# A change to a kernel

A Trainium2 kernel in raw Bass. Each change is traced through the code before it is run; then its result is given, and at the end why.

## The inputs

The reference program's inputs, by name, type and shape:

~~~text
L0_attn_x: float32 [1, 4096, 256]
L0_attn_ln_w: float32 [256]
L0_attn_ln_b: float32 [256]
L0_attn_W_in: float32 [256, 768]
L0_attn_conv_w: float32 [384, 3]
L0_attn_A: float32 [16, 16]
L0_attn_Bm: float32 [16, 384]
L0_attn_Cm: float32 [384, 16]
L0_attn_W_out: float32 [384, 256]
L0_ffn_sim_matrix: float32 [256, 16]
L0_ffn_gates: float32 [16]
L0_ffn_q_proj: float32 [16, 256, 128]
L0_ffn_k_proj: float32 [16, 256, 128]
L0_ffn_v_proj: float32 [16, 256, 128]
L0_ffn_o_proj: float32 [16, 128, 256]
L0_c: float32 [1, 256]
L0_wmod: float32 [256, 1536]
~~~

## The kernel

This version passes the check below. Parts that the changes do not touch are left out, as marked.

~~~python
from contextlib import ExitStack
import concourse.bass as bass
from concourse import mybir
F32 = mybir.dt.float32
F32R = mybir.dt.float32r
ALU = mybir.AluOpType
ACT = mybir.ActivationFunctionType
AX_X = mybir.AxisListType.X
def adaln_block_kernel(nc, x, ln_w, ln_b, w_in, conv_w, a_mat, a_mat_t, bm_t, cm_t, w_out,
                       sim, gates, q_proj, k_proj, v_proj, o_proj, cond, wmod, out):
    P = 128
    N, C = x.shape
    KC = C // P
    INNER = w_in.shape[1] // 2
    FI = INNER // P
    S = a_mat.shape[0]
    TAPS = conv_w.shape[1]
    E, _, H = q_proj.shape
    BT = 512
    TT = BT // P
    NB = N // BT
# ... lines 22 to 27 left out
    GT = BT * S // P
    SCAN = BT.bit_length() - 1
# ... lines 30 to 37 left out
    def upto(i, p, per, k=0):
        return i * (2 * per) + (p * per + k)
    def wait(eng, sem, value):
        if not isinstance(value, int) or value > 0:
            eng.wait_ge(sem, value)
    class Link:
        def __init__(self, eng, sem, per):
            self.eng, self.sem, self.per, self.n, self.base = eng, sem, per, 0, 0
        def block(self, i, p):
            assert self.n in (0, self.per), (self.sem, self.n)
            self.n, self.base = 0, upto(i, p, self.per)
        def done(self, ins):
            ins.then_inc(self.sem, 1)
            self.n += 1
        def wait(self):
            self.eng.wait_ge(self.sem, self.base + self.n)
# ... lines 54 to 64 left out
    with ExitStack() as whole:
# ... lines 66 to 69 left out
        def sem(name):
            return whole.enter_context(nc.semaphore(name))
# ... lines 72 to 75 left out
        modv = sb("modv", [P, 6, C])
# ... lines 77 to 79 left out
        ps = whole.enter_context(nc.psum_tensor("ps", [P, 8, 512], F32))
        memory = sb("memory", [P, 11 * C * TT + 768])
# ... lines 82 to 99 left out
        xt = carve([TT, C])
        hb = carve([TT, C])
        sg = carve([FI, BT])
        n2 = carve([TT, C], at=2 * X2_COLS)
        ht = carve([KC, BT], at=3 * X2_COLS)
        h2 = carve([TT, C])
        x2 = carve([TT, C])
        gy = carve([FI, BT])
        h2t = carve([KC, BT])
        wmod_at = taken[0]
        data = carve([FI, BT + TAPS - 1])
        cv = carve([FI, BT])
        wmod_ld = carve([KC, 6 * C], at=wmod_at)
# ... lines 113 to 116 left out
        powers_t = carve([2, P], at=6 * X2_COLS + FI * BT)
# ... lines 118 to 135 left out
        powers = sb("powers", [P, SCAN, pad + P])
# ... lines 137 to 144 left out
        wout = sb("wout", [P, FI, C])
# ... lines 146 to 151 left out
        cw = sb("cw", [P, FI, TAPS])
        bmt = sb("bmt", [P, FI, S])
        bst = sb("bst", [P, 3, TT, 6])
        mv = sb("mv", [P, 3, TT, 2])
        var_eps = sb("var_eps", [P, 3, TT])
        rs = sb("rs", [P, 3, TT])
# ... lines 158 to 160 left out
        carry = sb("carry", [P, 1])
# ... lines 162 to 188 left out
        pool_const = sem("pool_const")
        sig_ready = sem("sig_ready")
        win_hi_ready = sem("win_hi_ready")
# ... lines 192 to 197 stand in the diff
        parts_ready = sem("parts_ready")
        colnorm_mm = sem("colnorm_mm")
        col_ss = sem("col_ss")
# ... lines 201 to 204 left out
        mv_ready = sem("mv_ready")
# ... lines 206 to 208 left out
        ht_ready = sem("ht_ready")
        ht_lo_ready = sem("ht_lo_ready")
        proj_mm = sem("proj_mm")
        proj_evac = sem("proj_evac")
        conv_link = sem("conv_link")
# ... lines 214 to 216 left out
        u_ready = sem("u_ready")
        r_ready = sem("r_ready")
# ... lines 219 to 234 left out
        x2_ready = sem("x2_ready")
        h2_ready = sem("h2_ready")
        pool_b = sem("pool_b")
        mv2_ready = sem("mv2_ready")
        rs2_ready = sem("rs2_ready")
        sumsq_ready = sem("sumsq_ready")
        inv_norm_ready = sem("inv_norm_ready")
        h2_transposed = sem("h2_transposed")
# ... lines 243 to 260 left out
        max_red = sem("max_red")
        h_scaled = sem("h_scaled")
        win_free = sem("win_free")
# ... lines 264 to 278 stand in the diff
        def apart(eng):
            eng.sem_inc(carriers, 1)
        def pw_m(k, shift=0):
            return powers[:, k, pad - S * shift:pad - S * shift + P]
        with nc.Block() as block:
            @block.sync
            def _(sp):
                xv = tok_view(x)
                sp.dma_start(xt, xv[:, 0:TT, :]).then_inc(x_in, 16)
                cm_rows = [(cm_ld[n * S:(n + 1) * S, :], cm_t) for n in range(3)]
                params = [
# ... lines 290 to 295 left out
                    (sig_gates[:], gates.rearrange("(a e) -> a e", a=1).to_broadcast([P, E])),
                    (cw[:], conv_w.rearrange("(f p) j -> p f j", p=P)),
                    (bmt[:], bm_t.rearrange("(f p) s -> p f s", p=P)),
                    (wout[:], w_out.rearrange("(f p) n -> p f n", p=P)),
                ] + cm_rows
                assert len(params) == N_PARAMS
                for dst, src in params:
                    sp.dma_start(dst, src).then_inc(params_in, 16)
# ... lines 304 to 330 left out
                def x2_store(i, p):
                    sp.wait_ge(x2_ready, upto(i, p, 1, 1))
                    sp.dma_start(tok_view(x2_dram)[:, tiles(i, p, 0, TT), :], x2).then_inc(x2_out, 16)
                def x_load(i, p):
                    sp.wait_ge(r_ready, upto(i, p, 1, 0))
                    sp.dma_start(xt, xv[:, tiles(i, p, 0, TT), :]).then_inc(x_in, 16)
# ... lines 337 to 351 left out
                def slot(i, p, ahead):
                    if ahead >= 2:
                        x_load(i + 1, p)
                    if ahead >= 1:
                        states_round(*following(i, p))
                        x2_store(*following(i, p))
                    if ahead >= 2:
                        scan_load(i + 1, p)
                    if ahead == 0:
                        for g in range(NB):
                            if g == 0:
# ... lines 363 to 367 left out
                                sp.wait_ge(u_ready, NB)
# ... lines 369 to 384 left out
            def _(pool):
# ... lines 386 to 399 left out
                link_a, link_b = Link(pool, pool_a, POOL_A), Link(pool, pool_b, POOL_B)
                def inv_std(i, p, n):
                    pool.wait_ge(mv_ready, upto(i, p, 2, n + 1))
                    link_a.done(nc.gpsimd.tensor_tensor(var_eps[:, n], mv[:, n, :, 1], eps[:], ALU.add))
                    link_a.wait()
                    nc.gpsimd.tensor_tensor(rs[:, n], var_eps[:, n], minus_half[:], ALU.pow).then_inc(rs_ready, 1)
# ... lines 406 to 409 left out
                def low_hidden(i, p):
                    pool.wait_ge(ht_ready, upto(i, p, 1, 1))
                    nc.gpsimd.tensor_tensor(xt_lo[1 - p], ht, xt_hi[1 - p].bitcast(F32), ALU.subtract
                                            ).then_inc(ht_lo_ready, 1)
                def second_norm(i, p):
                    link_b.block(i, p)
                    pool.wait_ge(mv2_ready, upto(i, p, 1, 1))
                    link_b.done(nc.gpsimd.tensor_tensor(var_eps[:, 2], mv[:, 2, :, 1], eps[:], ALU.add))
                    link_b.wait()
                    nc.gpsimd.tensor_tensor(rs[:, 2], var_eps[:, 2], minus_half[:], ALU.pow).then_inc(rs2_ready, 1)
                def residual(i, p):
                    pool.wait_ge(n2_ready, upto(i, p, 1, 1))
                    ga = modv[:, 2:3, :].to_broadcast([P, TT, C])
                    nc.gpsimd.tensor_tensor(hb, hb, ga, ALU.mult).then_inc(h_scaled, 1)
                    wait(pool, x2_out, upto(i, p, 16, 0))
                    wait(pool, h2_ready, upto(i, p, 1, 0))
                    pool.wait_ge(h_scaled, upto(i, p, 1, 1))
                    nc.gpsimd.tensor_tensor(x2, xt, hb, ALU.add).then_inc(r_ready, 1)
                def conv_out(i, p):
                    pool.wait_ge(csig_ready, upto(i, p, 1, 1))
                    nc.gpsimd.tensor_tensor(sg, sg, cv, ALU.mult).then_inc(u_ready, 1)
                def row_norms(i, p):
                    pool.wait_ge(sumsq_ready, upto(i, p, 1, 1))
                    wait(pool, w_ready, upto(i, p, 1, 0))
                    apart(pool)
                    link_b.done(nc.gpsimd.tensor_scalar(sumsq[:], sumsq[:], 1e-24, None, ALU.max))
# ... lines 436 to 439 left out
                    nc.gpsimd.tensor_tensor(xt_lo[p], h2t, xt_hi[p].bitcast(F32), ALU.subtract
                                            ).then_inc(xlo_ready, 1)
                first_norms(0, 0)
                low_hidden(0, 0)
                pool.wait_ge(win_free, 1)
                residual(0, 0)
                conv_out(0, 0)
# ... lines 447 to 455 stand in the diff
                        residual(*a)
                pieces(2, (0, 0), (0, 1))
                def slot(i, p, ahead):
                    if ahead:
                        pieces(ahead, following(i, p), (i + 1, p))
                slots(pool, slot)
            @block.scalar
            def _(act):
# ... lines 464 to 466 left out
                nc.scalar.copy(win_hi, win).then_inc(win_hi_ready, 1)
                nc.scalar.copy(cm_parts[:], cm_ld).then_inc(cm_hi_ready, 1)
                act.wait_ge(pool_const, 1)
                nc.scalar.copy(ones_r[:], ones_f[0:1, :])
                def split_w(e0, e1):
                    for e in range(e0, e1):
                        act.wait_ge(w_in_sem[e % 2], 16 * 3 * (e // 2 + 1))
                        nc.scalar.copy(w_hi[:, :, e], wst[:, e % 2]).then_inc(w_hi_ready, 1)
                def hidden(i, p):
                    act.wait_ge(n2_transposed, upto(i, p, 1, 1))
                    wait(act, moe_mm, upto(i, p, STEPS, -2 * STEPS))
                    for k in range(KC):
                        nc.scalar.activation(ht[:, k], ps[:, X1 + k, :], ACT.Identity,
                                             bias=lnb[:, k:k + 1], scale=lnw[:, k:k + 1])
                        ins = nc.scalar.activation(xt_hi[1 - p][:, k], ps[:, X1 + k, :], ACT.Identity,
                                                   bias=lnb[:, k:k + 1], scale=lnw[:, k:k + 1])
# ... lines 483 to 488 stand in the diff
                            "p (f j) -> p f j", f=FI), 0.0)
                    else:
                        nc.scalar.copy(data[:, :, 0:TAPS - 1], data[:, :, BT:BT + TAPS - 1]).then_inc(halo_ready, 1)
                        act.wait_ge(halo_ready, upto(i, p, 1, 0))
                    for f in range(2 * FI):
# ... lines 494 to 500 stand in the diff
                            nc.scalar.activation(gy[:, f - FI], src, ACT.Sigmoid).then_inc(proj_evac, 1)
                def conv_sigmoid(i, p):
# ... lines 503 to 505 left out
                    nc.scalar.activation(sg, cv, ACT.Sigmoid).then_inc(csig_ready, 1)
                def bu_store(i, p):
                    act.wait_ge(bu_mm, upto(i, p, 1, 1))
                    wait(act, bu_out, upto(i, p, 16, 0))
                    nc.scalar.copy(bu[:], ps[0:S, X1, :]).then_inc(bu_ready, 1)
# ... lines 511 to 513 left out
                def row_squares(i, p):
                    act.wait_ge(h2_ready, upto(i, p, 1, 1))
                    wait(act, inv_norm_ready, upto(i, p, 1, 0))
                    wait(act, logits_mm, upto(i, p, 1, 0))
                    for t in range(TT):
                        ins = nc.scalar.activation(h2t[:, t // 2, (t % 2) * C:(t % 2 + 1) * C], h2[:, t], ACT.Square,
                                                   accum_out=sumsq[:, t:t + 1])
                    ins.then_inc(sumsq_ready, 1)
                def x_parts(i, p):
                    act.wait_ge(h2_transposed, upto(i, p, 1, 1))
                    act.wait_ge(sumsq_ready, upto(i, p, 1, 1))
                    src = ps[:, X1:X1 + 2, :]
                    nc.scalar.copy(h2t, src)
                    wait(act, moe_mm, upto(i, p, STEPS, -STEPS))
                    if not (isinstance(i, int) and 2 * i + p == NB - 1):
                        act.wait_ge(proj_mm, upto(i, p, 2 * FI, 4 * FI))
                    nc.scalar.copy(xt_hi[p], src).then_inc(h2t_ready, 1)
# ... lines 531 to 533 left out
                def evacuate(i, p, t):
                    act.wait_ge(qk_mm, upto(i, p, TT, t + 1))
                    wait(act, qk_out[t % 2], upto(i, p, 16 * TT // 2, 16 * (t // 2)))
                    nc.scalar.copy(qk_st[:, t % 2], ps[:, QK_BANK, 0:2 * P].rearrange("p (a n) -> p a n", a=2)
# ... lines 538 to 544 left out
                hidden(0, 0)
                project_out(0, 0, first=True)
                conv_sigmoid(0, 0)
# ... lines 548 to 559 stand in the diff
                        bu_store(*a)
                    exp(*c)
                    tile(2)
                    tile(3)
                pieces(2, (0, 0), (0, 1), lambda t: split_w(4 + 3 * t, 7 + 3 * t))
                def slot(i, p, ahead):
                    if ahead:
                        pieces(ahead, following(i, p), (i + 1, p), lambda t: evacuate(i, p, t))
                    else:
                        act.wait_ge(q_in, 16)
                        act.wait_ge(moe_mm, (NB - 1) * STEPS)
                        nc.scalar.copy(q_hi[:, 0], q_st[:, 0]).then_inc(q_hi_ready, 1)
                        for t in range(TT):
                            for g in (2 * t, 2 * t + 1):
                                if g < NB - 1:
                                    act.wait_ge(kv_in[g], 32)
                                    nc.scalar.copy(k_hi[:, g * BT:(g + 1) * BT], k_t[:, g * BT:(g + 1) * BT]
# ... lines 577 to 583 left out
            def _(dve):
                pre = Link(dve, pre_dve, 0)
                dve.wait_ge(params_in, 16 * N_PARAMS)
                dve.wait_ge(sig_ready, 1)
                pre.done(nc.vector.tensor_tensor(c_sig[:], c_sig[:], c_col[:], ALU.mult))
                pre.wait()
                for k in range(KC):
                    ins = nc.vector.tensor_copy(c_bc[:, k, :], c_sig[:, k:k + 1].to_broadcast([P, P]))
                pre.done(ins)
                pre.done(nc.vector.tensor_tensor(sim_sq[:], simt, simt, ALU.mult))
                dve.wait_ge(a_in, 16 * 2 * NB)
                dve.wait_ge(pool_const, 2)
                for blk in (powers[:, 0, pad:], powers_t[:, 0]):
                    ins = nc.vector.tensor_tensor(blk, blk, ident[:], ALU.add)
# ... lines 598 to 600 left out
                nc.vector.tensor_copy(modv[:, 0], mod_ps[:, 0])
                nc.vector.tensor_scalar(modv[:, 1], mod_ps[:, 1], 1.0, None, ALU.add)
                nc.vector.tensor_copy(modv[:, 3], mod_ps[:, 3])
                nc.vector.tensor_scalar(modv[:, 4], mod_ps[:, 4], 1.0, None, ALU.add)
                for n, g in enumerate((2, 5)):
                    nc.vector.tensor_copy(modv[:, g], mod_ps[:, g])
                    ins = nc.vector.tensor_scalar(g_tmp[:, n], mod_ps[:, g], 0.0, 2.0, ALU.is_ge, ALU.mult)
                pre.done(ins)
                pre.wait()
                for n, g in enumerate((2, 5)):
                    nc.vector.scalar_tensor_tensor(out=modv[:, g], in0=modv[:, g], scalar=-1.0,
                                                   in1=modv[:, g], op0=ALU.mult, op1=ALU.max)
                    ins = nc.vector.tensor_scalar(g_tmp[:, n], g_tmp[:, n], -1.0, None, ALU.add)
                pre.done(ins)
                pre.wait()
                for n, g in enumerate((2, 5)):
                    ins = nc.vector.scalar_tensor_tensor(out=modv[:, g], in0=modv[:, g], scalar=0.25,
                                                         in1=g_tmp[:, n], op0=ALU.max, op1=ALU.mult)
# ... lines 619 to 622 left out
                nc.vector.tensor_tensor(win_lo, win, win_hi.bitcast(F32), ALU.subtract).then_inc(win_free, 1)
                dve.wait_ge(cm_hi_ready, 1)
                third = slice(2 * S, 3 * S)
                nc.vector.tensor_tensor(cm_parts[third, :], cm_ld[third, :], cm_parts[third, :].bitcast(F32),
# ... lines 627 to 633 stand in the diff
                        dve.wait_ge(w_hi_ready, e + 1)
                        tt(w_lo[:, :, e], wst[:, e % 2], w_hi[:, :, e].bitcast(F32), ALU.subtract
                           ).then_inc(w_lo_ready, 1)
                def stats(src, n, chain):
                    for t in range(TT):
                        ins = nc.vector.bn_stats(bst[:, n, t], src[:, t])
                    chain.done(ins)
                    chain.wait()
                    apart(dve)
                    for t in range(TT):
                        ins = nc.vector.bn_aggr(mv[:, n, t], bst[:, n, t])
                    return ins
                def normalize(dst, src, n):
# ... lines 647 to 654 stand in the diff
                        dve.wait_ge(x_in, upto(i, p, 16, 16))
# ... lines 656 to 670 stand in the diff
                        wait(dve, bu_mm, upto(i, p, 1, 0))
                        dve.wait_ge(rs_ready, upto(i, p, 2, 2))
                        normalize(n2, hb, 1).then_inc(n2_ready, 1)
                def conv_piece(j, i, p):
# ... lines 675 to 691 stand in the diff
                def carry_in(i, p):
                    dve.wait_ge(scan_in, upto(i, p, 16, 16))
                    dve.wait_ge(carry_mm, upto(i, p, 1, 0))
                    tt(scan_s[0][0:S, 0:1], scan_s[0][0:S, 0:1], ps[0:S, X0, P:P + 1], ALU.add
                       ).then_inc(carry_added, 1)
                def scan_step(k, i, p):
                    if k == 0 and isinstance(i, int) and i == 0 and p == 0:
                        dve.wait_ge(scan_in, 16)
                    dve.wait_ge(scan_mm, upto(i, p, SCAN, k + 1))
                    tt(scan_s[(k + 1) % 2][:], scan_s[k % 2][:], ps[:, X0, (k % 2) * GT:(k % 2 + 1) * GT], ALU.add
                       ).then_inc(scan_add, 1)
                def state_parts(i, p):
                    dve.wait_ge(scan_add, upto(i, p, SCAN, SCAN))
                    wait(dve, st_out, upto(i, p, 32, 0))
                    nc.vector.tensor_copy(s_parts[:, 0], scan_s[SCAN % 2][:]).then_inc(s_hi_ready, 1)
                    dve.wait_ge(s_hi_ready, upto(i, p, 1, 1))
                    tt(s_parts[:, 1], scan_s[SCAN % 2][:], s_parts[:, 0].bitcast(F32), ALU.subtract
                       ).then_inc(s_parts_ready, 1)
                def gate_times_y(i, p):
                    dve.wait_ge(y_mm, upto(i, p, 1, 1))
                    dve.wait_ge(proj_evac, upto(i, p, 2 * FI, 2 * FI))
                    tt(gy, gy, ps[:, X0:X0 + FI, :], ALU.mult).then_inc(gy_ready, 1)
                def op(ins):
                    more.done(ins)
                out_ps = ps[:, X0:X0 + 2, :].rearrange("p b (t c) -> p (b t) c", c=C)
                def x2_piece(n, i, p):
# ... lines 718 to 750 stand in the diff
                    link = more
                    if n == 0:
                        dve.wait_ge(logits_mm, upto(i, p, 1, 1))
                        dve.wait_ge(inv_norm_ready, upto(i, p, 1, 1))
                        op(tt(lg[:], ps[:, X0, 0:TT * E].rearrange("p (t e) -> p t e", e=E),
                              wide(inv_norm[:].rearrange("p (t a) -> p t a", a=1)), ALU.mult))
                        link.wait()
                        op(tt(lg[:], lg[:], wide(sig_gates[:].rearrange("p (a e) -> p a e", a=1)), ALU.subtract))
                    elif n == 1:
                        link.wait()
                        ts(gated[:], lg[:], 0.0, None, ALU.max)
                        ts(hard[:], lg[:], 0.0, None, ALU.is_gt)
                        op(tr(top[:], lg[:], AX_X, ALU.max))
                        link.wait()
                        op(tr(g_max[:], gated[:], AX_X, ALU.max))
                    elif n == 2:
                        link.wait()
                        tt(shifted[:], gated[:], wide(g_max[:]), ALU.subtract).then_inc(shifted_ready, 1)
                        ts(inactive[:], g_max[:], 0.0, None, ALU.is_le)
                        op(tt(pick[:], lg[:], wide(top[:]), ALU.is_equal))
                        link.wait()
                        op(tt(pick[:], pick[:], rank[:], ALU.mult))
                    elif n == 3:
                        link.wait()
                        op(tr(top[:], pick[:], AX_X, ALU.max))
                        link.wait()
                        op(tt(first_hot[:], rank[:], wide(top[:]), ALU.is_equal))
                    elif n == 4:
                        link.wait()
                        op(nc.vector.scalar_tensor_tensor(out=lg_rest[:], in0=first_hot[:], scalar=-1e30,
                                                          in1=lg[:], op0=ALU.mult, op1=ALU.add))
                        link.wait()
                        op(tr(top[:], lg_rest[:], AX_X, ALU.max))
                    elif n == 5:
                        link.wait()
                        op(tt(pick[:], lg_rest[:], wide(top[:]), ALU.is_equal))
                        link.wait()
                        op(tt(pick[:], pick[:], rank[:], ALU.mult))
                    elif n == 6:
                        link.wait()
                        op(tr(top[:], pick[:], AX_X, ALU.max))
                        link.wait()
                        op(tt(pick[:], rank[:], wide(top[:]), ALU.is_equal))
                    elif n == 7:
                        link.wait()
                        op(tt(pick[:], pick[:], first_hot[:], ALU.add))
                        link.wait()
                        op(tt(pick[:], pick[:], wide(inactive[:]), ALU.mult))
                        link.wait()
                        op(tt(pick[:], pick[:], hard[:], ALU.add))
                    elif n == 8:
                        dve.wait_ge(exp_ready, upto(i, p, 1, 1))
                        link.wait()
                        op(tt(pick[:], pick[:], shifted[:], ALU.mult))
                        link.wait()
                        op(tr(w_sum[:], pick[:], AX_X, ALU.add))
                    elif n == 9:
                        link.wait()
                        op(nc.vector.reciprocal(w_sum[:], w_sum[:]))
                        link.wait()
                        op(tt(w_cur[:, p], pick[:], wide(w_sum[:]), ALU.mult))
# ... lines 812 to 818 stand in the diff
                    elif kind == "conv" and ahead >= 2:
                        conv_piece(n, *a)
                    elif kind == "carry":
                        carry_in(*c)
                    elif kind == "gate":
                        gate_times_y(*c)
                    elif kind == "x2":
                        x2_piece(n, *c)
                    elif kind == "route":
                        route_piece(n, *c)
                def max_piece(n):
# ... lines 830 to 837 stand in the diff
                ins.then_inc(sn_ready, 1)
                for k in range(1, SCAN):
                    dve.wait_ge(pow_mm, k)
# ... lines 841 to 847 stand in the diff
                norm_piece(1, 0, 1)
# ... lines 849 to 865 stand in the diff
                split_w(10, E)
                def slot(i, p, ahead):
                    c, a = following(i, p), (i + 1, p)
                    dve.wait_ge(w_ready, upto(i, p, 1, 1))
                    for s in range(STEPS):
                        t, e = divmod(s, E)
                        dve.wait_ge(moe_mm, upto(i, p, STEPS, s + 1))
                        src, w, dst = ps[:, s % MOE_BANKS, 0:H3], w_cur[:, p, t, e:e + 1], acc[:, t % 2]
                        if e == 0:
                            wait(dve, qk_mm, upto(i, p, TT, t - 1))
                            wait(dve, v_out[t % 2], upto(i, p, 16 * TT // 2, 16 * (t // 2)))
                            ts(dst, src, w, None, ALU.mult).then_inc(moe_acc, 1)
                        else:
                            dve.wait_ge(moe_acc, upto(i, p, STEPS, s))
                            nc.vector.scalar_tensor_tensor(out=dst, in0=src, scalar=w, in1=dst,
                                                           op0=ALU.mult, op1=ALU.add).then_inc(moe_acc, 1)
                        if ahead:
# ... lines 883 to 892 stand in the diff
                            max_piece((s - MAX_FROM) // 2)
                slots(dve, slot)
            @block.tensor
            def _(pe):
# ... lines 897 to 904 left out
                    ins = nc.tensor.matmul(ps[:, QK_BANK, 0:E], ones_f[:], sim_sq[:, k, :],
                                           start=(k == 0), stop=(k == KC - 1))
# ... lines 907 to 913 stand in the diff
                                                      n2[:, t, k * P:(k + 1) * P], ident[:])
                    ins.then_inc(n2_transposed, 1)
# ... lines 916 to 921 stand in the diff
                        for n, (a, b) in enumerate(((win_hi, xt_hi), (win_hi, xt_lo), (win_lo, xt_hi))):
                            ins = nc.tensor.matmul(ps[:, X0 + (f + 2) % 3, :], a[:, k, cols], b[1 - p][:, k, :],
                                                   start=(k == 0 and n == 0), stop=(k == KC - 1 and n == 2))
                    ins.then_inc(proj_mm, 1)
                def input_term(i, p):
                    pe.wait_ge(u_ready, upto(i, p, 1, 1))
                    pe.wait_ge(proj_evac, upto(i, p, 2 * FI, 2 * FI))
                    wait(pe, h2t_ready, upto(i, p, 1, 0))
                    for f in range(FI):
                        ins = nc.tensor.matmul(ps[0:S, X1, :], bmt[:, f, :], sg[:, f, :],
                                               start=(f == 0), stop=(f == FI - 1))
                    ins.then_inc(bu_mm, 1)
                def carry_piece(i, p):
                    pe.wait_ge(w_ready, upto(i, p, 1, 0))
                    pe.wait_ge(s_parts_ready, upto(i, p, 1, 0))
                    nc.tensor.matmul(ps[0:S, X0, P:P + 1], powers[:, 0, pad + P - S:pad + P],
                                     scan_s[SCAN % 2][:, GT - 1:GT], start=True, stop=True).then_inc(carry_mm, 1)
                def scan_piece(k, i, p, first=False):
                    d = 1 << k
                    if k:
                        pe.wait_ge(scan_add, upto(i, p, SCAN, k))
                    elif first:
                        pe.wait_ge(scan_in, 16)
                    else:
                        pe.wait_ge(carry_added, upto(i, p, 1, 0))
                    src, dst = scan_s[k % 2], ps[:, X0, (k % 2) * GT:(k % 2 + 1) * GT]
                    if d < GT:
                        nc.tensor.matmul(dst[:, d:GT], pw_m(k), src[:, 0:GT - d], start=True, stop=True)
                        ins = nc.tensor.matmul(dst[:, 0:d], pw_m(k, 1), src[:, GT - d:GT], start=True, stop=True)
# ... lines 951 to 959 stand in the diff
                    ins.then_inc(y_mm, 1)
                def out_piece(i, p):
                    pe.wait_ge(gy_ready, upto(i, p, 1, 1))
                    for t in range(TT):
                        dst = ps[:, X0 + t // 2, (t % 2) * C:(t % 2 + 1) * C]
                        for f in range(FI):
                            ins = nc.tensor.matmul(dst, gy[:, f, t * P:(t + 1) * P], wout[:, f, :],
                                                   start=(f == 0), stop=(f == FI - 1))
                    ins.then_inc(out_mm, 1)
                def h2_transposes(i, p):
                    pe.wait_ge(h2_ready, upto(i, p, 1, 1))
                    if not (isinstance(i, int) and 2 * i + p == NB - 1):
                        pe.wait_ge(proj_evac, upto(i, p, 2 * FI, 4 * FI))
                    for k in range(KC):
                        for t in range(TT):
                            ins = nc.tensor.transpose(ps[:, X1 + k, t * P:(t + 1) * P],
                                                      h2[:, t, k * P:(k + 1) * P], ident[:])
                    ins.then_inc(h2_transposed, 1)
# ... lines 978 to 999 left out
                n2_transposes(0, 0)
                pe.wait_ge(win_free, 1)
                for f in range(2 * FI):
                    project(f, 0, 0)
                pe.wait_ge(col_ss, 1)
                for k in range(1, SCAN):
# ... lines 1006 to 1009 left out
                input_term(0, 0)
                pe.wait_ge(pow_ready, SCAN)
# ... lines 1012 to 1021 stand in the diff
                pe.wait_ge(sn_ready, 1)
                logits_piece(0, 0)
                input_term(0, 1)
                pe.wait_ge(w_lo_ready, E)
                def slot(i, p, ahead):
                    c, a = following(i, p), (i + 1, p)
                    pe.wait_ge(xlo_ready, upto(i, p, 1, 1))
                    for s in range(STEPS):
# ... lines 1030 to 1036 left out
                                    w_part[:, k, e].rearrange("p t h -> p (t h)"),
                                    start=(k == 0 and n == 0), stop=(k == KC - 1 and n == 2))
                        ins.then_inc(moe_mm, 1)
# ... lines 1040 to 1051 stand in the diff
                                h2_transposes(*c)
                            if s == PE_LOGITS:
                                logits_piece(*c)
                        if ahead >= 2:
                            if s == PE_TRANSPOSE_N2:
                                n2_transposes(*a)
                            if PE_PROJECT <= s < PE_PROJECT + 2 * FI:
                                project(s - PE_PROJECT, *a)
                            if s == PE_BU:
                                input_term(*a)
                        if not ahead and s >= MAX_FROM and (s - MAX_FROM) % 2 == 0 and (s - MAX_FROM) // 2 < MAX_EARLY:
# ... lines 1063 to 1071 left out
        o_hi = sb("o_hi", [P, E, C], F32R)
        o_lo = sb("o_lo", [P, E, C], F32R)
        o_stage = k_t.rearrange("p (e c) -> p e c", e=E)
        PB = 3
# ... lines 1076 to 1084 left out
        y = carve([2, C], at=2 * N + 4 * BT)
        yo = carve([2, C], at=2 * N + 4 * BT + 2 * C)
        x2b = sb("x2b", [P, TT, C])
# ... lines 1088 to 1114 left out
        S_BANK, MAX_BANK, O_BANK, Y_BANK, NEG_BANK = 0, 2, 3, 5, 7
# ... lines 1116 to 1131 left out
        with nc.Block() as block:
# ... lines 1133 to 1151 left out
            def _(pool):
                def finish_tile(i, p, t):
                    pool.wait_ge(y_acc, upto(i, p, TT * E, (t + 1) * E))
                    wait(pool, out_done[t % 2], upto(i, p, 16 * TT // 2, 16 * (t // 2)))
                    nc.gpsimd.tensor_tensor(yo[:, t % 2], y[:, t % 2], modv[:, 5], ALU.mult).then_inc(yo_scaled, 1)
# ... lines 1157 to 1159 left out
                    nc.gpsimd.tensor_tensor(yo[:, t % 2], yo[:, t % 2], x2b[:, t], ALU.add).then_inc(yo_ready, 1)
                def body(i, p, first, last):
# ... lines 1162 to 1180 left out
            def _(act):
# ... lines 1182 to 1184 left out
                def split_q(i, p):
                    act.wait_ge(q_in, upto(i, p, 16, 16))
                    nc.scalar.copy(q_hi[:, p], q_st[:, p]).then_inc(q_hi_ready, 1)
                def split_v(g):
                    act.wait_ge(kv_in[g], 32)
                    nc.scalar.copy(v_hi[:, g * TT:(g + 1) * TT], v_all[:, g * TT:(g + 1) * TT]).then_inc(v_hi_ready, 1)
                def max_row(i, p):
                    act.wait_ge(neg_mm, upto(i, p, 1, 1))
                    nc.scalar.copy(neg_row[:, p], ps[0:1, NEG_BANK, :]).then_inc(neg_row_ready, 1)
                def start():
                    last_keys = slice(N - BT, N)
                    act.wait_ge(kv_in[NB - 1], 32)
                    nc.scalar.copy(k_hi[:, last_keys], k_t[:, last_keys]).then_inc(k_hi_ready, 1)
# ... lines 1198 to 1201 left out
                def body(i, p, first, last):
                    more = not last and not (isinstance(i, int) and i == NB // 2 - 1)
                    for j in range(NT):
# ... lines 1205 to 1210 left out
                        if first and O_FROM <= j < O_FROM + E // 2:
                            pair = slice(2 * (j - O_FROM), 2 * (j - O_FROM) + 2)
                            nc.scalar.copy(o_hi[:, pair], o_stage[:, pair]).then_inc(o_hi_ready, 1)
# ... lines 1214 to 1226 left out
                    nc.scalar.copy(ot_hi[:, p], ps[:, O_BANK + p, :]).then_inc(ot_hi_ready, 1)
# ... lines 1228 to 1231 left out
            def _(dve):
# ... lines 1233 to 1270 left out
                def low_part(i, p, j):
                    dve.wait_ge(p_hi_ready, upto(i, p, NT, j + 1))
                    wait(dve, pv_mm, upto(i, p, NT, j - PB + 1))
                    nc.vector.tensor_tensor(p_lo[:, j % PB], pf[:, j % PB], p_hi[:, j % PB].bitcast(F32),
                                            ALU.subtract).then_inc(p_lo_ready, 1)
                def accumulate(i, p, j):
                    t, pair = divmod(j, PAIRS)
                    dve.wait_ge(o_mm, upto(i, p, NT, j + 1))
                    for n in range(2):
                        e = 2 * pair + n
                        src, w = ps[:, Y_BANK + j % 2, n * C:(n + 1) * C], w_out_s[:, p, t, e:e + 1]
                        if e == 0:
                            wait(dve, yo_ready, upto(i, p, TT, t - 1))
                            nc.vector.tensor_scalar(y[:, t % 2], src, w, None, ALU.mult).then_inc(y_acc, 1)
                        else:
                            dve.wait_ge(y_acc, upto(i, p, TT * E, t * E + e))
                            nc.vector.scalar_tensor_tensor(out=y[:, t % 2], in0=src, scalar=w, in1=y[:, t % 2],
                                                           op0=ALU.mult, op1=ALU.add).then_inc(y_acc, 1)
                def body(i, p, first, last):
# ... lines 1290 to 1305 left out
                    nc.vector.tensor_tensor(w_out_s[:, p], w_all[:, tiles(i, p, 0, TT), :],
                                            inv_sum[:].to_broadcast([P, TT, E]), ALU.mult).then_inc(w_out_ready, 1)
                    dve.wait_ge(ot_hi_ready, upto(i, p, 1, 1))
                    nc.vector.tensor_tensor(ot_lo[:, p], ps[:, O_BANK + p, :], ot_hi[:, p].bitcast(F32),
                                            ALU.subtract).then_inc(ot_lo_ready, 1)
# ... lines 1311 to 1318 left out
            def _(pe):
# ... lines 1320 to 1333 left out
                def scores(i, p, j):
# ... lines 1335 to 1338 left out
                    keys, dst = slice(j * P, (j + 1) * P), ps[:, S_BANK + j % 2, :]
# ... lines 1340 to 1342 left out
                    nc.tensor.matmul(dst, ones_r[:], neg_row[:, p], start=False, stop=True).then_inc(s_mm, 1)
                def values(i, p, j):
# ... lines 1345 to 1347 left out
                    dst, buf = ps[:, O_BANK + p, :], j % PB
                    nc.tensor.matmul(dst, v_hi[:, j], p_hi[:, buf], start=(j == 0), stop=False)
                    nc.tensor.matmul(dst, v_lo[:, j], p_hi[:, buf], start=False, stop=False)
                    nc.tensor.matmul(dst, v_hi[:, j], p_lo[:, buf], start=False, stop=(j == NT - 1)).then_inc(pv_mm, 1)
                def project(i, p, j):
# ... lines 1353 to 1357 left out
                    rows, dst = slice(t * P, (t + 1) * P), ps[:, Y_BANK + j % 2, :]
# ... lines 1359 to 1421 left out
~~~

## The check

Each version is built for the chip and then run in the instruction-level simulator with its race detector on. The run must end, and the outputs must be finite and agree with the reference within bounds. A version can fail by a data race, a semaphore race, a deadlock, NaN or inf, wrong values, a read of memory that it has not written, or a refusal by the build. The simulator fills memory that was never written with NaN and refuses most reads of bytes that still belong to an earlier tile. The race detector takes semaphore waits and drains, with what follows from them, as order. Queue order serves between TensorE's matmuls and transposes, except in the row-tile case below; on another engine it does not order a compute instruction's write after an earlier compute instruction's read, whatever the distance. It also counts as data races, when nothing orders them, two engines on one PSUM bank and 32-partition quadrant, reads included; two matmuls from different row tiles of one tiling mode into one bank and quadrant; and two Pool instructions in which different Q7 cores both read or both write the same 16 partitions, the cores being counted from each operand's start partition. A wait on an engine's compute instruction covers its earlier compute instructions. Most reads of SBUF or PSUM bytes last written under another tensor's name are refused, padding included.

## Change 1, to the kernel above

~~~diff
--- before.py
+++ after.py
@@ -192,6 +192,7 @@
         cm_hi_ready = sem("cm_hi_ready")
         pre_dve = sem("pre_dve")
         sn_ready = sem("sn_ready")
+        wout_ready = sem("wout_ready")
         col_inv_ready = sem("col_inv_ready")
         mod_mm = sem("mod_mm")
         mod_ready = sem("mod_ready")
@@ -264,15 +265,16 @@
         STEPS = TT * E
         MOE_BANKS, QK_BANK = 4, 7
         X0, X1, X2 = 4, 5, 6
-        DVE_A, DVE_B, POOL_A, POOL_B = 5, 25, 2, 2
+        DVE_A, DVE_B, POOL_A, POOL_B = 4, 23, 2, 2
+        DVE_ROUTE = 45
         N_PARAMS = 13
         MAX_FROM, MAX_EARLY = 6, TT * (KG - 1)
-        PE_SCAN, PE_Y, PE_OUT, PE_TRANSPOSE_N2, PE_PROJECT = 1, 16, 19, 22, 27
-        PE_TRANSPOSE_H2, PE_LOGITS, PE_BU, DVE_ROUTE = 35, 40, 45, 42
+        SCAN_AT = {1 + 2 * k: k for k in range(SCAN)}
+        PE_TRANSPOSE_N2, PE_Y, PE_OUT, PE_PROJECT, PE_TRANSPOSE_H2, PE_LOGITS, PE_BU = 19, 22, 26, 30, 39, 43, 48
         DVE_PIECES = {
-            0: ("carry", 0), 11: ("norm", 0), 13: ("norm", 1), 14: ("norm", 2), 15: ("norm", 3), 16: ("norm", 4),
-            17: ("gate", 0), 18: ("norm", 5), 20: ("x2", 0), 21: ("x2", 1), 22: ("x2", 2), 23: ("x2", 3),
-            26: ("x2", 4), 27: ("x2", 5), 29: ("x2", 6), 31: ("conv", 0), 33: ("conv", 1), 35: ("conv", 2),
+            0: ("carry", 0), 2: ("norm", 0), 6: ("norm", 1), 9: ("norm", 2), 12: ("norm", 3), 15: ("norm", 4),
+            23: ("gate", 0), 28: ("x2", 0), 30: ("x2", 1), 32: ("x2", 2), 33: ("x2", 3), 36: ("x2", 4),
+            34: ("conv", 0), 38: ("conv", 1),
         }
         def tiles(i, p, t=0, n=1):
             return bass.ds(i * (2 * TT) + p * TT + t, n)
@@ -447,9 +449,8 @@
                 def pieces(ahead, c, a):
                     if ahead >= 2:
                         first_norms(*a)
+                        low_hidden(*a)
                     second_norm(*c)
-                    if ahead >= 2:
-                        low_hidden(*a)
                     row_norms(*c)
                     if ahead >= 2:
                         conv_out(*a)
@@ -483,6 +484,7 @@
                     ins.then_inc(ht_ready, 1)
                 def project_out(i, p, first=False):
                     wait(act, conv_ready, upto(i, p, 1, 0))
+                    wait(act, u_ready, upto(i, p, 1, 0))
                     if first:
                         act.wait_ge(mod_mm, 1)
                         nc.scalar.mul(data[:, :, 0:TAPS - 1], ident[:, 0:FI * (TAPS - 1)].rearrange(
@@ -494,7 +496,8 @@
                         act.wait_ge(proj_mm, upto(i, p, 2 * FI, f + 1))
                         src = ps[:, X0 + (f + 2) % 3, :]
                         if f < FI:
-                            nc.scalar.copy(data[:, f, TAPS - 1:], src).then_inc(proj_evac, 1)
+                            nc.scalar.copy(data[:, f, TAPS - 1:], src)
+                            nc.scalar.mul(cv[:, f], src, cw[:, f, TAPS - 1:TAPS]).then_inc(proj_evac, 1)
                         else:
                             if f == FI:
                                 wait(act, out_mm, upto(i, p, 1, 0))
@@ -548,12 +551,13 @@
                 split_w(1, 4)
                 bu_store(0, 0)
                 def pieces(ahead, c, a, tile):
+                    if ahead >= 2:
+                        hidden(*a)
                     tile(0)
                     if ahead >= 2:
-                        hidden(*a)
                         project_out(*a)
+                    tile(1)
                     row_squares(*c)
-                    tile(1)
                     x_parts(*c)
                     if ahead >= 2:
                         conv_sigmoid(*a)
@@ -627,7 +631,7 @@
                                         ALU.subtract).then_inc(parts_ready, 1)
                 dve.wait_ge(mod_ready, 1)
                 link, more = Link(dve, dve_a, DVE_A), Link(dve, dve_b, DVE_B)
-                taps = Link(dve, conv_link, 2)
+                taps = Link(dve, conv_link, TAPS - 2)
                 tt, tr, ts = nc.vector.tensor_tensor, nc.vector.tensor_reduce, nc.vector.tensor_scalar
                 def split_w(e0, e1):
                     for e in range(e0, e1):
@@ -647,8 +651,16 @@
                     for t in range(TT):
                         ins = ts(dst[:, t], src[:, t], mv[:, n, t, 0:1], rs[:, n, t:t + 1], ALU.subtract, ALU.mult)
                     return ins
-                def wide_c(n):
-                    return modv[:, n:n + 1, :].to_broadcast([P, TT, C])
+                def modulate(dst, src, n, first):
+                    for t in range(TT):
+                        ins = nc.vector.scalar_tensor_tensor(out=dst[:, t], in0=src[:, t], scalar=mv[:, n, t, 0:1],
+                                                             in1=modv[:, first], op0=ALU.subtract, op1=ALU.mult)
+                    return ins
+                def shift(dst, n, second):
+                    for t in range(TT):
+                        ins = nc.vector.scalar_tensor_tensor(out=dst[:, t], in0=dst[:, t], scalar=rs[:, n, t:t + 1],
+                                                             in1=modv[:, second], op0=ALU.mult, op1=ALU.add)
+                    return ins
                 def norm_piece(n, i, p):
                     if n == 0:
                         link.block(i, p)
@@ -656,15 +668,13 @@
                         stats(xt, 0, link).then_inc(mv_ready, 1)
                     elif n == 1:
                         wait(dve, r_ready, upto(i, p, 1, 0))
+                        dve.wait_ge(mv_ready, upto(i, p, 2, 1))
+                        link.done(modulate(hb, xt, 0, 1))
+                    elif n == 2:
+                        link.wait()
                         dve.wait_ge(rs_ready, upto(i, p, 2, 1))
-                        link.done(normalize(hb, xt, 0))
-                    elif n == 2:
-                        link.wait()
-                        link.done(tt(hb, hb, wide_c(1), ALU.mult))
+                        link.done(shift(hb, 0, 0))
                     elif n == 3:
-                        link.wait()
-                        link.done(tt(hb, hb, wide_c(0), ALU.add))
-                    elif n == 4:
                         link.wait()
                         stats(hb, 1, link).then_inc(mv_ready, 1)
                     else:
@@ -675,17 +685,13 @@
                     if j == 0:
                         taps.block(i, p)
                         dve.wait_ge(proj_evac, upto(i, p, 2 * FI, FI))
-                        wait(dve, u_ready, upto(i, p, 1, 0))
                     else:
                         taps.wait()
                     for f in range(FI):
-                        src, w = data[:, f, j:j + BT], cw[:, f, j:j + 1]
-                        if j == 0:
-                            ins = ts(cv[:, f], src, w, None, ALU.mult)
-                        else:
-                            ins = nc.vector.scalar_tensor_tensor(out=cv[:, f], in0=src, scalar=w, in1=cv[:, f],
-                                                                 op0=ALU.mult, op1=ALU.add)
-                    if j < TAPS - 1:
+                        ins = nc.vector.scalar_tensor_tensor(out=cv[:, f], in0=data[:, f, j:j + BT],
+                                                             scalar=cw[:, f, j:j + 1], in1=cv[:, f],
+                                                             op0=ALU.mult, op1=ALU.add)
+                    if j < TAPS - 2:
                         taps.done(ins)
                     else:
                         ins.then_inc(conv_ready, 1)
@@ -718,33 +724,28 @@
                     if n == 0:
                         more.block(i, p)
                         dve.wait_ge(out_mm, upto(i, p, 1, 1))
-                        wait(dve, h2_transposed, upto(i, p, 1, 0))
-                        wait(dve, sumsq_ready, upto(i, p, 1, 0))
-                        op(tt(h2, out_ps, wide_c(2), ALU.mult))
+                        dve.wait_ge(r_ready, upto(i, p, 1, 1))
+                        tt(x2, x2, out_ps, ALU.add).then_inc(x2_ready, 1)
                     elif n == 1:
-                        dve.wait_ge(r_ready, upto(i, p, 1, 1))
-                        more.wait()
-                        tt(x2, x2, h2, ALU.add).then_inc(x2_ready, 1)
-                    elif n == 2:
                         dve.wait_ge(x2_ready, upto(i, p, 1, 1))
                         for t in range(TT):
                             ins = nc.vector.bn_stats(bst[:, 2, t], x2[:, t])
                         op(ins)
-                    elif n == 3:
+                    elif n == 2:
                         more.wait()
                         apart(dve)
                         for t in range(TT):
                             ins = nc.vector.bn_aggr(mv[:, 2, t], bst[:, 2, t])
                         ins.then_inc(mv2_ready, 1)
-                    elif n == 4:
-                        dve.wait_ge(rs2_ready, upto(i, p, 1, 1))
-                        op(normalize(h2, x2, 2))
-                    elif n == 5:
-                        more.wait()
-                        op(tt(h2, h2, wide_c(4), ALU.mult))
+                    elif n == 3:
+                        wait(dve, h2_transposed, upto(i, p, 1, 0))
+                        wait(dve, sumsq_ready, upto(i, p, 1, 0))
+                        dve.wait_ge(mv2_ready, upto(i, p, 1, 1))
+                        op(modulate(h2, x2, 2, 4))
                     else:
                         more.wait()
-                        tt(h2, h2, wide_c(3), ALU.add).then_inc(h2_ready, 1)
+                        dve.wait_ge(rs2_ready, upto(i, p, 1, 1))
+                        shift(h2, 2, 3).then_inc(h2_ready, 1)
                 def wide(a):
                     return a.to_broadcast([P, TT, E])
                 def route_piece(n, i, p):
@@ -812,7 +813,7 @@
                     else:
                         link.wait()
                         nc.vector.tensor_copy(w_all[:, tiles(i, p, 0, TT), :], w_cur[:, p]).then_inc(w_ready, 1)
-                X2_PIECES, ROUTE_PIECES = 7, 11
+                NORM_PIECES, X2_PIECES, ROUTE_PIECES = 5, 5, 11
                 def piece(n, kind, c, a, ahead):
                     if kind == "norm" and ahead >= 2:
                         norm_piece(n, *a)
@@ -830,8 +831,9 @@
                     g, t = divmod(n, TT)
                     dve.wait_ge(max_mm, n + 1)
                     tr(mx[:, t, g:g + 1], ps[:, X0 + n % 2, :], AX_X, ALU.max).then_inc(max_red, 1)
-                for n in range(6):
+                for n in range(NORM_PIECES):
                     norm_piece(n, 0, 0)
+                tt(wout[:], wout[:], modv[:, 2:3, :].to_broadcast([P, FI, C]), ALU.mult).then_inc(wout_ready, 1)
                 dve.wait_ge(col_inv_ready, 1)
                 for k in range(KC):
                     ins = tt(sn[:, k], simt[:, k], col_inv[:], ALU.mult)
@@ -841,7 +843,7 @@
                     nc.vector.tensor_copy(powers[:, k, pad:], ps[:, QK_BANK, 0:P])
                     nc.vector.tensor_copy(powers_t[:, k % 2], ps[:, QK_BANK, P:2 * P]).then_inc(pow_ready, 1)
                 split_w(0, 1)
-                for n in range(TAPS):
+                for n in range(TAPS - 1):
                     conv_piece(n, 0, 0)
                 split_w(1, 4)
                 norm_piece(0, 0, 1)
@@ -849,17 +851,14 @@
                 for k in range(SCAN):
                     scan_step(k, 0, 0)
                 state_parts(0, 0)
-                for n in range(2, 6):
+                for n in range(2, NORM_PIECES):
                     norm_piece(n, 0, 1)
                 gate_times_y(0, 0)
                 split_w(4, 7)
-                for n in range(4):
+                for n in range(X2_PIECES):
                     x2_piece(n, 0, 0)
-                conv_piece(0, 0, 1)
-                for n in range(4, X2_PIECES):
-                    x2_piece(n, 0, 0)
-                conv_piece(1, 0, 1)
-                conv_piece(2, 0, 1)
+                for n in range(TAPS - 1):
+                    conv_piece(n, 0, 1)
                 split_w(7, 10)
                 for n in range(ROUTE_PIECES):
                     route_piece(n, 0, 0)
@@ -883,10 +882,10 @@
                             if s in DVE_PIECES:
                                 kind, n = DVE_PIECES[s]
                                 piece(n, kind, c, a, ahead)
-                            if PE_SCAN <= s < PE_SCAN + SCAN:
-                                scan_step(s - PE_SCAN, *c)
-                            if s == PE_SCAN + SCAN - 1:
-                                state_parts(*c)
+                            if s in SCAN_AT:
+                                scan_step(SCAN_AT[s], *c)
+                                if SCAN_AT[s] == SCAN - 1:
+                                    state_parts(*c)
                             if s >= DVE_ROUTE and s - DVE_ROUTE < ROUTE_PIECES:
                                 route_piece(s - DVE_ROUTE, *c)
                         elif s >= MAX_FROM and (s - MAX_FROM) % 2 == 1 and (s - MAX_FROM) // 2 < MAX_EARLY:
@@ -907,7 +906,6 @@
                 ins.then_inc(colnorm_mm, 1)
                 def n2_transposes(i, p):
                     pe.wait_ge(n2_ready, upto(i, p, 1, 1))
-                    wait(pe, x2_ready, upto(i, p, 1, 0))
                     for k in range(KC):
                         for t in range(TT):
                             ins = nc.tensor.transpose(ps[:, X1 + k, t * P:(t + 1) * P],
@@ -916,6 +914,7 @@
                 def project(f, i, p):
                     if f == 0:
                         pe.wait_ge(ht_lo_ready, upto(i, p, 1, 1))
+                        wait(pe, x2_ready, upto(i, p, 1, 0))
                     wait(pe, proj_evac, upto(i, p, 2 * FI, f - 2))
                     cols = slice(f * P, (f + 1) * P)
                     for k in range(KC):
@@ -951,9 +950,11 @@
                     else:
                         ins = nc.tensor.matmul(dst, pw_m(k, d // GT), src[:], start=True, stop=True)
                     ins.then_inc(scan_mm, 1)
-                def y_piece(i, p):
+                def y_piece(i, p, ahead):
                     pe.wait_ge(st_in, upto(i, p, 48, 48))
                     pe.wait_ge(bu_ready, upto(i, p, 1, 1))
+                    if ahead >= 2:
+                        pe.wait_ge(ht_ready, upto(i, p, 1, 2))
                     for f in range(FI):
                         ins = nc.tensor.matmul(ps[:, X0 + f, :], cm_parts[:, f * P:(f + 1) * P], st_parts[:],
                                                start=True, stop=True)
@@ -1012,10 +1013,11 @@
                 for k in range(SCAN):
                     scan_piece(k, 0, 0, first=True)
                 pe.wait_ge(bu_ready, 1)
+                n2_transposes(0, 1)
                 pe.wait_ge(parts_ready, 1)
-                y_piece(0, 0)
+                pe.wait_ge(wout_ready, 1)
+                y_piece(0, 0, 2)
                 out_piece(0, 0)
-                n2_transposes(0, 1)
                 for f in range(2 * FI):
                     project(f, 0, 1)
                 h2_transposes(0, 0)
@@ -1040,12 +1042,12 @@
                         if e == 2 and t:
                             qk_transposes(i, p, t - 1)
                         if ahead:
-                            if s == PE_SCAN - 1:
+                            if s == 0:
                                 carry_piece(*c)
-                            if PE_SCAN <= s < PE_SCAN + SCAN:
-                                scan_piece(s - PE_SCAN, *c)
+                            if s in SCAN_AT:
+                                scan_piece(SCAN_AT[s], *c)
                             if s == PE_Y:
-                                y_piece(*c)
+                                y_piece(*c, ahead)
                             if s == PE_OUT:
                                 out_piece(*c)
                             if s == PE_TRANSPOSE_H2:
~~~

### Trace

1. Diff in order.
 - Semaphores: `wout_ready` is added.
 - Constants: `DVE_A` 5 to 4, `DVE_B` 25 to 23, `DVE_ROUTE` 45, scan steps at `1 + 2 * k`, new PE and DVE positions.
 - Pool: `low_hidden` moves ahead of `second_norm`.
 - ACT: `project_out` waits on `u_ready` and writes the last tap into `cv`; `hidden` moves before `tile(0)`, and `tile(1)` before `row_squares`.
 - DVE: `taps` size is `TAPS - 2`; `modulate`/`shift` replace normalize plus two passes; conv loses its first multiply; x2 loses the gate multiply and moves the `h2` waits; `wout` is scaled once.
 - PE: the `x2_ready` wait moves from `n2_transposes` to `project`; `y_piece` waits on `ht_ready`; the prologue order changes.

2. Do the link counts match? `norm_piece` calls `done` in n=0 (inside `stats`), n=1, n=2 and n=3 (inside `stats`), so 4 equals `DVE_A`. The x2 pieces call `op` in n=1 and n=3. They used to do so four times of 25, leaving 21 for routing; 2 + 21 = 23. The old `Link(dve, conv_link, 2)` with conv pieces 0, 1, 2 gives TAPS = 3. The new link size is 1: j=0 calls `done`, j=1 increments `conv_ready`. All three counts balance at the next `block` assert.

3. Arithmetic of the norms. `modulate` gives (x - mean) * modv[1], and `shift` multiplies by rs and adds modv[0]. For x2 it is modv[4], then modv[3]. modv[1] and modv[4] already hold 1 + scale, so the value is the old one. Operands are [P, C] with [P, 1] scalars, all in SBUF from partition 0.

4. Same-engine order in these pieces. n=1 reads `mv` after `dve.wait_ge(mv_ready, upto(i, p, 2, 1))`. n=2 updates `hb` in place after `link.wait()` and `rs_ready`. n=3 waits on the link before `stats`. Overwriting `hb` in n=1 follows `r_ready`, after Pool's residual read. For x2, n=3 waits on `mv2_ready`, and n=4 has `more.wait()` and `rs2_ready`. Pool rewrites `rs` only after the next block's `mv_ready`, a later DVE instruction. Each reader is covered.

5. Which waits left x2 n=0? `h2_transposed` and `sumsq_ready` guarded the write of `h2`. The first `h2` write is now in n=3, where both stand. n=0 writes `x2` in place after `r_ready` and `out_mm`, with a single PSUM input, which is legal on VectorE. Pool's next `x2` write waits on `x2_out` and `h2_ready`; the `h2_ready` increment comes after `modulate` has read x2.

6. `wout` scaling. `wout` arrives with the params, for which DVE waited. modv[2] is complete before the `mod_ready` wait. PE waits on `wout_ready` before `out_piece(0, 0)`. out times gate by column equals the product with a column-scaled `wout`, so the value holds. Residual keeps its own gate on `hb`.

7. `cv` written by ACT. For f < FI the copy fills `data[:, f, 2:]`, and `nc.scalar.mul` forms src * cw[f, 2], exactly the tap dropped from DVE. `proj_evac` sits on the second instruction and covers the copy, so PE cannot reuse the bank before both reads. Can ACT overwrite `cv` while it is read? DVE's accesses end at `conv_ready`, Pool's read at `u_ready`, and ACT's own sigmoid read precedes `csig_ready`, hence `u_ready`. DVE reads `cv` after `proj_evac` reaches FI. Is `cw` loaded? ACT passed `n2_transposed`, which follows DVE's `params_in` wait.

8. Overlays: `cv` lies over `wmod_ld`. The first trip waits on `mod_mm` before `data` and `cv` are written. Other carves in that region are left out. n2 is placed at `2 * X2_COLS`, and `carve` itself is left out, so n2 (and perhaps part of ht) may share bytes with sg. n2's write keeps `bu_mm`, and ht follows `n2_transposed`. The sigmoid write into sg follows conv, then `proj_evac`, then `project`, which waited on `ht_lo_ready`.

9. The moved PE wait is the sharpest question: can `n2_transposes(a)` at s=19 hit banks 5 and 6 in use? `x_parts(i, p)` read them before `xlo_ready`, awaited at slot start. ACT evacuations of c ended before `input_term(c)`. `bu_store(c)` reads bank 5; the scan input is loaded from the stored bu, `carry_in` waits on `scan_in`, and PE's k=0 scan waits on `carry_added` at s=1. The scan-load body itself is left out. The old x2 read of bank 5 precedes the previous `project`, which now waits on `x2_ready`. In the prologue `pe.wait_ge(bu_ready, 1)` stands directly ahead.

10. After the transposes, `y_piece(c)` at s=22 overwrites banks 4 to 4+FI-1. ACT's `hidden(a)` must be finished: with c as index m, a is m+1, and `upto(i, p, 1, 2)` is m+2, the count after a. `project` f=0 writes bank 6 and f=1 bank 4. `x2_ready(c)` orders them behind DVE's reading of `out_ps`, and that behind the gate's read.

11. Deadlock in a middle slot, with E=16 from the four prologue splits ending at 16 and STEPS=64. BT=512 gives SCAN=9, at s=1 to 17; `state_parts` runs at 17. norm 0, 1, 2, 3, 4 run at 2, 6, 9, 12, 15; Pool's `first_norms(a)` is first in its pieces. PE 19 needs n2 from 15. ACT runs `hidden(a)` first, then `tile(0)` from PE s=18. y 22, gate 23, out 26, x2 28, project from 30. conv 0 at 34 needs three evacuations. h2 is ready at 36, transposes 39, logits 43, bu 48, route from 45. Route n=8 at 53 needs exp, which follows `bu_store(a)`, served by PE at 48. No wait points forward.

12. Last trips: with ahead 1 `y_piece` skips the `ht_ready` wait and no n2 transposes run, consistent with no `hidden`.

13. Prologue deadlock. DVE runs scans, norms of (0,1), then the gate. PE transposes (0,1) before y; ACT `hidden(0, 1)` is first in pieces, so `ht_ready` reaches 2. ACT `split_w(4, 7)` may need w_lo of e=4, which DVE gives after the gate, already released. `split_w(7, 10)` before `row_squares` may need w_lo of e=7; DVE reaches it after x2 and conv of (0,1). Those need `rs2_ready` and `project_out(0, 1)`, not `row_squares`. It unwinds. Pool's `low_hidden(0, 1)` needs only `ht_ready` 2. The SP weight-load order is left out.

14. Weighing: no fault was found on the printed lines. The riskiest new access is the early write of banks 5 and 6 by `n2_transposes`, closed towards y by `pe.wait_ge(ht_ready, upto(i, p, 1, 2))` and towards the past by `carry_added` and `xlo_ready`. Remaining doubt lies in left-out carves and SP order. The forecast is a pass.

Verdict before the run: it passes the check (chance of passing: 84 in 100).

### Result

The version passed the check.

## Why change 1 passed

A near version deadlocked:

~~~text
DeadlockException: Deadlock detected!
simulate(): machine quiescent with 14 timeline(s) still parked — deadlock:
  Core 0: PE waits for PL, PL waits for DVE, DVE waits for PE.
  The program has branches, so an instruction said to be still to come may never run.
  Core 0: PE is stuck at I-6337 (EventSemaphore, just before kernel.py:923): ht_lo_ready (Sem131) is 2 and must be >= 3. PL I-593 (TensorTensor, kernel.py:414) would add 1, but comes 2 instructions after I-589, where PL is stuck; 3 more instructions would add to it.
  Core 0: PL 
~~~

From that version to this one:

~~~diff
--- before.py
+++ after.py
@@ -450,7 +450,6 @@
                     if ahead >= 2:
                         first_norms(*a)
+                        low_hidden(*a)
                     second_norm(*c)
-                    if ahead >= 2:
-                        low_hidden(*a)
                     row_norms(*c)
                     if ahead >= 2:
~~~

The easiest place to break was the Pool queue within a slot. PE reaches `project(0, *a)` at s = 30 and stops at `pe.wait_ge(ht_lo_ready, upto(i, p, 1, 1))`; Pool's `low_hidden(*a)` supplies that count. `second_norm(*c)` waits for `mv2_ready`, which comes from x2 piece 2, now at DVE step 32. That step needs `moe_mm` at s + 1 = 33, and PE issues that matmul only after s = 30.

Here `low_hidden(*a)` stands directly after `first_norms(*a)`, so it needs only `ht_ready`, from ACT's `hidden(*a)`, itself fed by the transposes at s = 19.

The near version keeps `second_norm(*c)` first. Its message gives the ring PE, PL, DVE, PE, with `ht_lo_ready` at 2 and 3 required. That is `upto(1, 0, 1, 1)`, the first slot's a = (1, 0). The increment sits in I-593, 2 instructions after I-589, where PL is stuck. The printed part does not say what I-589 waits for; likely `mv2_ready`.

The earlier kernel had the old Pool order but ran the `mv2_ready` piece at step 23, before project at 27. The change moved these to 32 and 30, which made the Pool move necessary. The rule, from the code and the message, is that a queue blocked at a wait issues nothing behind it. A chip run of the near version is not run.

The trace in hindsight. No step's conclusion proved false here. Step 4 slips in one reason: Pool rewrites `rs[:, 2]` after the next block's `mv2_ready`, not its `mv_ready`, which DVE gives at steps 2 and 12, before the x2 `shift` at 36; that reader is covered all the same. Step 11 decided the outcome: its positions (transposes 19, project 30, transposes of h2 39, logits 43, route 8 at 53) recount correctly, and its conclusion holds. But it never follows `low_hidden(a)` against `second_norm(c)` on Pool, the order that carries the slot; step 13 checks `low_hidden(0, 1)` in the prologue alone. Step 14 names the bank access as riskiest, whereas the near run shows the Pool order to be critical. Step 11's three evacuations rest on FI, which the printed shapes give as 384 // 128 = 3. Steps 6, 8, 9 and 13 lean partly on left-out lines (the `mod_ready` path, `carve`, the scan load, the weight loads); the pass settles these doubts for the simulator only.

To carry over. When pieces of an interleaved schedule are moved, check each helper engine's queue: work that an earlier step needs must not stand behind a wait met only by a later step, here 30 against 32.
